# A change to a kernel

A Trainium2 kernel in raw Bass. Each change is traced through the code before it is run; then its result is given, and at the end why.

## The inputs

From the reference program:

~~~python
kernel_name = 'mk_perceiver_d4_seqx_r8_5e0c7f'
~~~

The reference program's inputs, by name, type and shape:

~~~text
x: float32 [128, 32, 128]
ctx_2048: float32 [128, 257, 256]
mask_BxS2_if0: int32 [128, 257]
L0_xattn_W_in: float32 [128, 128]
L0_xattn_b_in: float32 [128]
L0_xattn_g_res: float32 [128]
L0_xattn_g_init: float32 [256]
L0_attn_Wq: float32 [128, 128]
L0_attn_Wk: float32 [128, 32]
L0_attn_Wv: float32 [128, 32]
L0_attn_Wo: float32 [128, 128]
L0_ffn_w_q: float32 [128, 2048]
L0_ffn_bn_gamma: float32 [2048]
L0_ffn_bn_beta: float32 [2048]
L0_ffn_keys: float32 [8, 32, 2, 128]
L0_ffn_down_embed: float32 [1024, 128]
L0_ffn_up_embed: float32 [1024, 128]
L1_xattn_w_qkv: float32 [384, 128]
L1_xattn_w_proj: float32 [128, 128]
L1_xattn_b_proj: float32 [128]
L1_attn_W_in: float32 [128, 512]
L1_attn_conv_w: float32 [256, 1, 4]
L1_attn_W_x: float32 [256, 32]
L1_attn_W_dt: float32 [16, 256]
L1_attn_b_dt: float32 [256]
L1_attn_W_Bp: float32 [16, 256]
L1_attn_D_param: float32 [256]
L1_attn_W_out: float32 [256, 128]
L1_ffn_W_fc: float32 [512, 128]
L1_ffn_ln_w: float32 [512]
L1_ffn_ln_b: float32 [512]
L1_ffn_W_proj: float32 [128, 512]
L2_xattn_Wq: float32 [128, 1024]
L2_xattn_Wkv: float32 [256, 2048]
L2_xattn_null_kv: float32 [2, 64]
L2_xattn_Wout: float32 [1024, 128]
L2_xattn_ln_scale: float32 [128]
L2_xattn_ln_bias: float32 [128]
L2_attn_Wq: float32 [128, 128]
L2_attn_bq: float32 [128]
L2_attn_Wk: float32 [128, 128]
L2_attn_bk: float32 [128]
L2_attn_Wv: float32 [128, 128]
L2_attn_bv: float32 [128]
L2_attn_temperature: float32 [16, 1, 1]
L2_ffn_w1: float32 [512, 128]
L2_ffn_b1: float32 [512]
L2_ffn_w2: float32 [128, 512]
L2_ffn_b2: float32 [128]
L3_xattn_W_in: float32 [128, 128]
L3_xattn_b_in: float32 [128]
L3_xattn_g_res: float32 [128]
L3_xattn_g_init: float32 [256]
L3_attn_Wf: float32 [128, 1, 1]
L3_attn_Wi: float32 [128, 1, 1]
L3_attn_Wh: float32 [128, 1, 1]
L3_ffn_W_lin: float32 [128, 128]
L3_ffn_b_lin: float32 [128]
L3_ffn_gate_w: float32 [8, 128]
L3_ffn_left: float32 [8, 128, 4]
L3_ffn_right: float32 [8, 4, 128]
~~~

## The kernel

This version passes the check below. Parts that the changes do not touch are left out, as marked.

~~~python
from contextlib import ExitStack
import concourse.bass as bass
import numpy as np
from concourse import mybir
F32 = mybir.dt.float32
BF16 = mybir.dt.bfloat16
I32 = mybir.dt.int32
U32 = mybir.dt.uint32
ALU = mybir.AluOpType
ACT = mybir.ActivationFunctionType
X = mybir.AxisListType.X
XY = mybir.AxisListType.XY
ds = bass.ds
B, SEQ, D = 128, 32, 128
CTX, CD = 257, 256
P = 128
BT = P // SEQ
TILES = B * SEQ // P
HEADS = 16
G = 4
# ... lines 21 to 41 left out
    scale = 1.0 / np.sqrt(hd)
# ... lines 43 to 46 left out
    lag = np.where((k >= j) & (k // SEQ == j // SEQ), k - j, 0)
# ... lines 48 to 52 left out
        self.nc, self.dram, self.sems = nc, dram, []
# ... lines 54 to 60 left out
        self.psum = ctx.enter_context(nc.psum_tensor("psum", [P, 8, 512], F32))
    def c(self, name):
        return self.const[:, CONST_AT[name]:CONST_AT[name] + CONST_WIDTHS[name]]
    def sem(self, name):
        handle = self.nc.alloc_semaphore(name=name)
        self.sems.append(handle)
        return handle
# ... lines 68 to 72 left out
    def __init__(self, core, stage, name, S, bank, transposed=True, rms=False, pack=1):
        nc = core.nc
        self.core, self.nc, self.S, self.bank, self.rms, self.pack = core, nc, S, bank, rms, pack
        sb = lambda n, w: stage.enter_context(nc.sbuf_tensor(f"{name}_front_{n}_sb", [P, S, w], F32))
# ... lines 77 to 79 left out
            self.xnT = sb("xnT", P)
        self.moments, self.rstd_done, self.normed, self.turned, self.xnT_done = (
            core.sem(f"{name}_front_{n}") for n in ("moments", "rstd_done", "normed", "turned", "xnT_done"))
    def streams(self, only):
        return range(self.S) if only is None else range(only, only + 1)
    def dve_moments(self, dve, n, only=None):
        dve.drain()
        for s in self.streams(only):
            self.nc.vector.bn_stats(self.stats[:, s, :], self.core.x[:, ds(n + s, 1), :])
        dve.drain()
        for s in self.streams(only):
            self.nc.vector.bn_aggr(self.mv[:, s, :], self.stats[:, s, :]).then_inc(self.moments, 1)
    def pool_rstd(self, pool, n, only=None):
        streams = self.streams(only)
        lo, hi, count = streams[0], streams[-1] + 1, len(streams)
        var = self.mv[:, lo:hi, 1:2]
        column = lambda k: self.var[:, lo:hi, k:k + 1]
        spread_s = lambda t: t[:, :].rearrange("p (s a) -> p s a", a=1).to_broadcast([P, count, 1])
        eps, half = spread_s(self.core.eps), spread_s(self.core.half)
        pool.wait_ge(self.moments, n + hi)
        self.nc.gpsimd.tensor_tensor(column(0), var, eps, ALU.add)
        if self.rms:
            pool.drain()
            self.nc.gpsimd.tensor_tensor(column(1), column(0), eps, ALU.mult)
            pool.drain()
            self.nc.gpsimd.tensor_tensor(column(0), column(1), var, ALU.add)
        pool.drain()
        self.nc.gpsimd.tensor_tensor(self.rstd[:, lo:hi, :], column(0), half, ALU.pow).then_inc(self.rstd_done, count)
    def dve_normalise(self, dve, n, only=None):
        for s in self.streams(only):
            dve.wait_ge(self.rstd_done, n + s + 1)
            self.nc.vector.tensor_scalar(self.xn[:, s, :], self.core.x[:, ds(n + s, 1), :], self.mv[:, s, 0:1],
                                         self.rstd[:, s, :], ALU.subtract, ALU.mult).then_inc(self.normed, 1)
    def pe_transpose(self, pe, n, only=None):
        for s in self.streams(only):
            pe.wait_ge(self.normed, n + s + 1)
            self.nc.tensor.transpose(self.bank(s)[:, 0:P], self.xn[:, s, :],
                                     self.core.c("ident")).then_inc(self.turned, 1)
    def act_copy(self, act, n, only=None):
# ... lines 119 to 123 left out
def load(eng, items, sem):
    for dst, src in items:
        eng.dma_start(dst, src).then_inc(sem, 16)
    return 16 * len(items)
def add_to_x(core, t, update):
    return core.nc.vector.tensor_tensor(core.x[:, ds(t, 1), :], core.x[:, ds(t, 1), :], update, ALU.add)
def over_steps(eng, steps, step):
    with eng.Fori(0, steps - 1) as it:
        step(it, True)
    step(steps - 1, False)
# ... lines 134 to 143 left out
    nc, dram = core.nc, core.dram
    LOADS = 4
    with ExitStack() as st:
        sb = lambda n, shape, dt=F32: st.enter_context(nc.sbuf_tensor(f"start_{n}", shape, dt))
# ... lines 148 to 161 left out
        halves = sb("halves", [P, TILES])
# ... lines 163 to 259 left out
def depool_cross(core, name):
    nc, dram = core.nc, core.dram
    S, PACK = 8, 4
    with ExitStack() as st:
        sb = lambda n, shape, dt=F32: st.enter_context(nc.sbuf_tensor(f"{name}_{n}", shape, dt))
# ... lines 265 to 271 left out
        front = Front(core, st, name, S, lambda s: core.psum[:, s // PACK, s % PACK * P:s % PACK * P + P], rms=True,
                      pack=PACK)
        out = lambda u: core.psum[:, 2 + u, :].rearrange("p (s d) -> p s d", d=D)
        w_in, w_done, copied, patch_done, x_b_done, out_done, added = (core.sem(f"{name}_{n}") for n in (
            "w_in", "w_done", "copied", "patch_done", "x_b_done", "out_done", "added"))
        block = st.enter_context(nc.Block())
        U = S // PACK
# ... lines 279 to 288 left out
            def step(it, more):
                for u in range(U):
                    pool.wait_ge(out_done, it * U + u + 1)
                    nc.gpsimd.tensor_tensor(patch[:, 4 * u:4 * u + 4, :], core.ctx_n[:, ds(it * S + 4 * u, PACK), :], g4,
                                            ALU.mult).then_inc(patch_done, 1)
                for u in range(U):
                    pool.wait_ge(added, it * U + u + 1)
                    nc.gpsimd.tensor_tensor(x_b[:, 4 * u:4 * u + 4, :], core.x[:, ds(it * S + 4 * u, PACK), :], b4,
                                            ALU.add).then_inc(x_b_done, 1)
                if more:
                    front.pool_rstd(pool, (it + 1) * S)
# ... lines 300 to 312 left out
            def step(it, more):
                if more:
                    front.dve_moments(dve, (it + 1) * S)
                    dve.wait_ge(front.turned, (it + 1) * S)
                    front.dve_normalise(dve, (it + 1) * S)
                for u in range(U):
                    dve.wait_ge(out_done, (it + 1) * U + u + 1)
                    x = core.x[:, ds(it * S + 4 * u, PACK), :]
                    dve.wait_ge(x_b_done, it * U + u + 1)
                    nc.vector.tensor_tensor(x, x_b[:, 4 * u:4 * u + 4, :], out(u), ALU.add).then_inc(added, 1)
# ... lines 323 to 347 left out
    nc, dram = core.nc, core.dram
    W = 4
    with ExitStack() as st:
        sb = lambda n, shape, dt=F32: st.enter_context(nc.sbuf_tensor(f"{name}_{n}", shape, dt))
# ... lines 352 to 366 left out
        front = Front(core, st, name, W, bank_a)
# ... lines 368 to 389 left out
            def step(t, j, live):
                if live(3):
                    normalise(t - 3, (j - 3) % W)
                if live(-1):
                    front.pool_rstd(pool, t + 1 - (j + 1) % W, only=(j + 1) % W)
                if live(1):
                    mask(t - 1, (j - 1) % W)
# ... lines 397 to 400 left out
            def turn_copy(t, s):
                act.wait_ge(turned, t + 1)
                nc.scalar.copy(probT[:, s, :, :], bank_a(s).rearrange("p (b w) -> p b w", b=BT)).then_inc(probT_done, 1)
# ... lines 404 to 413 left out
            def step(t, j, live):
                if live(0):
                    front.act_copy(act, t - j, only=j)
                if live(3):
                    turn_copy(t - 3, (j - 3) % W)
                if live(0):
                    v_copy(t, j)
                if live(3):
                    mix_copy(t - 3, (j - 3) % W)
                if live(2):
                    exp(t - 2, (j - 2) % W)
# ... lines 425 to 475 left out
            def project(t, s):
                pe.wait_ge(front.xnT_done, t + 1)
                for f in range(4):
                    nc.tensor.matmul(bank_b(s)[:, f * P:(f + 1) * P], w_qk[:, f, :], front.xnT[:, s, :], start=True, stop=True)
                for b in range(BT):
                    for g in range(G):
                        last = nc.tensor.matmul(bank_a(s)[32 * g:32 * g + 32, b * 32:(b + 1) * 32],
                                                front.xnT[:, s, b * 32:(b + 1) * 32], w_v[:, g, :], start=True, stop=True)
                last.then_inc(projected, 1)
# ... lines 485 to 490 left out
            def turn(t, s):
                pe.wait_ge(normal, t + 1)
                for b in range(BT):
                    last = nc.tensor.transpose(bank_a(s)[:, b * P:(b + 1) * P],
                                               prob[:, s, b * G:(b + 1) * G, :].rearrange("p g k -> p (g k)"), core.c("ident"))
                last.then_inc(turned, 1)
# ... lines 497 to 508 left out
            def step(t, j, live):
                if live(0):
                    if live(4):
                        pe.wait_ge(added, t - 3)
                    front.pe_transpose(pe, t - j, only=j)
                if live(3):
                    turn(t - 3, (j - 3) % W)
                if live(0):
                    project(t, j)
                if live(3):
                    mix(t - 3, (j - 3) % W)
                    out(t - 3, (j - 3) % W)
                if live(1):
                    score(t - 1, (j - 1) % W)
            pe.wait_ge(w_in, 16 * (2 + G))
            pipelined(pe, W, -1, 4, step)
def product_key_experts(core, name):
    nc, dram = core.nc, core.dram
    H, K, TOP, KG = 8, 32, 8, 16
    E = K * K
    with ExitStack() as outer:
        keep = lambda n, shape, dt=F32: outer.enter_context(nc.sbuf_tensor(f"{name}_{n}", shape, dt))
# ... lines 531 to 536 left out
        S, RING = 2, 4
        sb = keep
# ... lines 539 to 545 left out
        bias = sb("bias", [P, S, H])
# ... lines 547 to 558 left out
        front = Front(core, outer, f"{name}2", S, lambda s: core.psum[:, 7, 0:P])
# ... lines 560 to 635 left out
        def _(dve):
# ... lines 637 to 641 left out
            def tops(s, groups):
                for g in groups:
                    ins = nc.vector.max(top[:, s, g, :], sims[:, s, g, :])
# ... lines 645 to 760 left out
def query_keys(core, name, w_sim, b_sim, down, up, experts_in):
    nc, dram = core.nc, core.dram
    S, KG, K = 4, 16, 32
    TOKENS = B * SEQ
    with ExitStack() as st:
        sb = lambda n, shape, dt=F32: st.enter_context(nc.sbuf_tensor(f"{name}_keys_{n}", shape, dt))
# ... lines 767 to 780 left out
        halves = sb("halves", [P, KG])
        front = Front(core, st, f"{name}1", S, None, transposed=False)
# ... lines 783 to 803 left out
        def _(dve):
# ... lines 805 to 818 left out
            for k in range(4):
                ins = nc.vector.tensor_tensor(spread_w[:, k * 512:(k + 1) * 512], w_q[:, k * 512:(k + 1) * 512],
# ... lines 821 to 871 left out
def context_attention(core, name):
    nc, dram = core.nc, core.dram
    KEYS = CTX + SEQ
    scale = 8 ** -0.5
    with ExitStack() as outer:
        keep = lambda n, shape, dt=F32: outer.enter_context(nc.sbuf_tensor(f"{name}_{n}", shape, dt))
# ... lines 878 to 883 left out
        w_in, v_sent = core.sem(f"{name}_w_in"), core.sem(f"{name}_v_sent")
# ... lines 885 to 987 left out
        def _(act):
            def exps(t, b):
                for g in range(G):
                    act.wait_ge(maxed, (t * BT + b) * G + g + 1)
                    ins = nc.scalar.activation(prob[:, b % 2, g, :], scores(g), ACT.Exp, bias=nmax[:, b % 2, g:g + 1],
                                               accum_out=total[:, b % 2, g:g + 1])
                ins.then_inc(exped, 1)
            def tile(t, before, last):
                for b in range(BT):
# ... lines 997 to 1001 left out
                    nc.scalar.copy(endT[:, b % 2, :, :], turned_end).then_inc(end_copied, 1)
            act.wait_ge(zeroed, 1)
# ... lines 1004 to 1043 left out
        def _(pe):
            def score(t, b):
                pe.wait_ge(k_in[b], (t + 1) * 16)
                pe.wait_ge(prepared, t * BT + b + 1)
                for g in range(G):
                    rows = slice(32 * g, 32 * g + 32)
                    ins = nc.tensor.matmul(scores(g), q_bd[rows, b % 2, :, :].rearrange("p j w -> p (j w)"),
                                           k_all[rows, b, :], start=True, stop=True)
                ins.then_inc(scored, 1)
            def turn(t, b):
                n = t * BT + b
                turns = lambda k: [nc.tensor.transpose(turned_bank(k)[:, g, :], prob[:, b % 2, g, k * P:(k + 1) * P],
                                                       core.c("ident")) for g in range(G)][-1]
                pe.wait_ge(copied1, n + 1)
                turns(1).then_inc(turned1, 1)
                pe.wait_ge(copied0, n + 1)
                turns(0).then_inc(turned0, 1)
                pe.wait_ge(end_copied, n + 1)
                pe.wait_ge(ended, n + 1)
                for s in range(2):
                    ins = nc.tensor.transpose(turned_end[:, s, :],
                                              end[:, b % 2, 2 * s:2 * s + 2, :].rearrange("p g k -> p (g k)"), core.c("ident"))
                ins.then_inc(turned_tail, 1)
            def project(t):
                nc.tensor.matmul(OUT, attnT[:, :], w_proj[:, :], start=True, stop=False)
                nc.tensor.matmul(OUT, core.ones[0:1, :], b_proj[:, :], start=False, stop=True).then_inc(out_done, 1)
            def mix_values(t, b, before):
# ... lines 1071 to 1086 left out
                for g in range(G):
                    ins = nc.tensor.matmul(mix(g), v_end[:, g % 2, b, g // 2, :], endT[:, b % 2, g // 2, :],
                                           start=False, stop=True)
                ins.then_inc(mixed, 1)
# ... lines 1091 to 1100 left out
            pe.sem_inc(scored, BT)
            pe.sem_inc(spread_out, 2)
            pe.sem_inc(mixed, 2)
            for done in (copied0, copied1, end_copied):
                pe.sem_inc(done, 1)
# ... lines 1106 to 1111 left out
def own_qkv(core, name, qT, kT, v, v_rows, v_sent, scale, w_in, w_proj, b_proj):
    nc, dram = core.nc, core.dram
    S, U = 8, 2
    with ExitStack() as st:
        w = st.enter_context(nc.sbuf_tensor(f"{name}_w", [D, 3 * D], F32))
        front = Front(core, st, name, S, lambda s: core.psum[:, s // 4, s % 4 * P:s % 4 * P + P], pack=4)
        made, q_done, kv_done = (core.sem(f"{name}_own_{n}") for n in ("made", "q_done", "kv_done"))
# ... lines 1119 to 1133 left out
        def _(act):
            with act.Fori(0, TILES // S) as it:
                front.act_copy(act, it * S)
                for u in range(U):
                    act.wait_ge(made, it * U + u + 1)
                    nc.scalar.activation(qT[:, ds(it * S + 4 * u, 4), :], tiles(core.psum[:, 2 + u, :]), ACT.Copy,
                                         scale=scale).then_inc(q_done, 1)
# ... lines 1141 to 1149 left out
        @block.tensor
        def _(pe):
            pe.wait_ge(w_in, 48)
            pe.sem_inc(q_done, U)
            with pe.Fori(0, TILES // S) as it:
                front.pe_transpose(pe, it * S)
                for u in range(U):
                    xnT = front.xnT[:, 4 * u:4 * u + 4, :].rearrange("p s w -> p (s w)")
                    pe.wait_ge(front.xnT_done, it * S + 4 * u + 4)
                    pe.wait_ge(q_done, it * U + u + 1)
                    nc.tensor.matmul(core.psum[:, 2 + u, :], w[:, 0:D], xnT, start=True, stop=True)
                    nc.tensor.matmul(core.psum[:, 4 + u, :], w[:, D:2 * D], xnT, start=True, stop=True)
                    for s in range(4):
                        last = nc.tensor.matmul(core.psum[:, 6 + u, s * P:(s + 1) * P], front.xnT[:, 4 * u + s, :],
                                                w[:, 2 * D:3 * D], start=True, stop=True)
# ... lines 1165 to 1343 stand in the diff
    C = H // P
    with ExitStack() as st:
        sb = lambda n, shape, dt=F32: st.enter_context(nc.sbuf_tensor(f"{name}_{n}", shape, dt))
        w_fc = sb("w_fc", [D, H])
        w_proj = sb("w_proj", [P, C, D])
        ln_w = sb("ln_w", [P, C])
        ln_b = sb("ln_b", [P, C])
        row = sb("row", [1, D])
        mass = sb("mass", [P, 2])
        limit = sb("limit", [P, 2, 2])
        low = sb("low", [P, H])
        h = sb("h", [P, S, H])
        hT = sb("hT", [P, S, C, P])
        h_stats, h_mv = sb("h_stats", [P, S, 6]), sb("h_mv", [P, S, 2])
        h_var, h_rstd = sb("h_var", [P, S, 1]), sb("h_rstd", [P, S, 1])
        bank_a = lambda s: core.psum[:, 2 * s, :]
        bank_b = lambda s: core.psum[:, 2 * s + 1, :]
        front = Front(core, st, name, S, bank_a)
        (w_in, masses, summed, w_done, row_made, row_done, wide, gelued, h_moments, h_rstd_done, h_normed, turned,
         hT_done, out_done, added) = (core.sem(f"{name}_{n}") for n in (
# ... lines 1364 to 1371 left out
        def _(pool):
            def step(it, more):
                n = it * S
                for s in range(S):
                    pool.wait_ge(h_moments, n + s + 1)
                    nc.gpsimd.tensor_tensor(h_var[:, s, :], h_mv[:, s, 1:2], core.eps[:, :], ALU.add)
                pool.drain()
                for s in range(S):
                    nc.gpsimd.tensor_tensor(h_rstd[:, s, :], h_var[:, s, :], core.half[:, :],
                                            ALU.pow).then_inc(h_rstd_done, 1)
                if more:
                    front.pool_rstd(pool, n + S)
# ... lines 1384 to 1386 left out
        def _(act):
            act.wait_ge(row_made, 1)
            nc.scalar.copy(row[:, :], core.psum[0:1, 6, 0:D]).then_inc(row_done, 1)
            with act.Fori(0, TILES // S) as it:
# ... lines 1391 to 1395 left out
                for s in range(S):
                    act.wait_ge(turned, n + s + 1)
                    nc.scalar.copy(hT[:, s, :, :], bank_a(s).rearrange("p (c w) -> p c w", c=C)).then_inc(hT_done, 1)
        @block.vector
        def _(dve):
# ... lines 1401 to 1420 left out
            def step(it, more):
                n = it * S
                for s in range(S):
                    dve.wait_ge(gelued, n + s + 1)
                    nc.vector.bn_stats(h_stats[:, s, :], h[:, s, :])
                dve.drain()
                for s in range(S):
                    nc.vector.bn_aggr(h_mv[:, s, :], h_stats[:, s, :]).then_inc(h_moments, 1)
                for s in range(S):
                    dve.wait_ge(h_rstd_done, n + s + 1)
                    nc.vector.tensor_scalar(h[:, s, :], h[:, s, :], h_mv[:, s, 0:1], h_rstd[:, s, :], ALU.subtract,
                                            ALU.mult).then_inc(h_normed, 1)
                if more:
                    front.dve_moments(dve, n + S)
                    front.dve_normalise(dve, n + S)
                for s in range(S):
                    dve.wait_ge(out_done, n + s + 1)
                    add_to_x(core, n + s, bank_b(s)[:, 0:D]).then_inc(added, 1)
# ... lines 1439 to 1442 left out
        def _(pe):
# ... lines 1444 to 1451 left out
            pe.sem_inc(added, S)
            pe.wait_ge(row_done, 1)
            with pe.Fori(0, TILES // S) as it:
                n = it * S
                front.pe_transpose(pe, n)
                for s in range(S):
                    pe.wait_ge(added, n + s + 1)
                    pe.wait_ge(front.xnT_done, n + s + 1)
                    nc.tensor.matmul(bank_b(s), front.xnT[:, s, :], w_fc[:, :], start=True, stop=True).then_inc(wide, 1)
                for s in range(S):
# ... lines 1462 to 1465 left out
                    last.then_inc(turned, 1)
# ... lines 1467 to 1472 left out
def wide_context_attention(core, name):
    with ExitStack() as outer:
        keep = lambda n, shape, dt=F32: outer.enter_context(core.nc.sbuf_tensor(f"{name}_{n}", shape, dt))
# ... lines 1476 to 1479 left out
        xnT = keep("xnT", [D, TILES, P])
# ... lines 1481 to 1485 left out
def fold_weights(core, name, m_h, u_h, w_null, v_null, last_rows):
    nc, dram = core.nc, core.dram
    F = 64
    with ExitStack() as st:
        sb = lambda n, shape, dt=F32: st.enter_context(nc.sbuf_tensor(f"{name}_{n}", shape, dt))
# ... lines 1491 to 1494 left out
        rows = sb("rows", [B, HEADS, D])
        rows_made, rows_done, rows_out = (core.sem(f"{name}_{n}") for n in ("rows_made", "rows_done", "rows_out"))
        qk_in, vo_in, diag_done, m_made, m_out, u_made, u_out, null_made = (core.sem(f"{name}_{n}") for n in (
# ... lines 1498 to 1569 left out
def transposed_tokens(core, name, xnT, w_null, null_tok):
    nc = core.nc
    S, U = 8, 2
    with ExitStack() as st:
        front = Front(core, st, name, S, lambda s: core.psum[:, s // 4, s % 4 * P:s % 4 * P + P], transposed=False, pack=4)
# ... lines 1575 to 1606 left out
def wide_attention(core, name, st, m_h, u_h, v_null, last_rows, xnT, null_tok):
    nc, dram = core.nc, core.dram
# ... lines 1609 to 1612 left out
    sb = lambda n, shape, dt=F32: st.enter_context(nc.sbuf_tensor(f"{name}_{n}", shape, dt))
# ... lines 1614 to 1636 left out
     lastT_done, mixed, mix_out, tail_in, out_done, z_copied, z_done, z_used) = (core.sem(f"{name}_{n}") for n in (
         "ln_in", "zeroed", "q_made", "q_out", "null_first", "null_rest", "scored", "maxed", "exped",
         "scaled", "turned", "probT_done", "lastT_done", "mixed", "mix_out", "tail_in", "out_done", "z_copied",
         "z_done", "z_used"))
# ... lines 1641 to 1722 left out
    def _(act):
        def exps(t, u):
            s = u % 2
            act.wait_ge(maxed, t * UNITS + u + 1)
            for g in range(2):
                ins = nc.scalar.activation(prob[:, s, g, :], scores(s)[:, g, :], ACT.Exp,
                                           bias=nmax[:, s, g:g + 1], accum_out=total[:, s, g:g + 1])
# ... lines 1730 to 1879 left out
def folded_attention(core, name):
    nc, dram = core.nc, core.dram
    S = 4
    CH = S * BT
    with ExitStack() as st:
        sb = lambda n, shape, dt=F32: st.enter_context(nc.sbuf_tensor(f"{name}_{n}", shape, dt))
# ... lines 1886 to 1889 left out
        bias = sb("bias", [P, 3 * D])
# ... lines 1891 to 1893 left out
        rows = sb("rows", [P, 2, 3, CH, SEQ])
# ... lines 1895 to 1905 left out
        front = Front(core, st, name, S, bank_a)
# ... lines 1907 to 1935 left out
                def step(it, more):
                    if more:
                        front.dve_moments(dve, (it + 1) * S)
                        dve.wait_ge(front.turned, (it + 1) * S)
                        front.dve_normalise(dve, (it + 1) * S)
                    for s in range(S):
                        dve.wait_ge(projected, it * S + s + 1)
                        nc.vector.tensor_tensor(qkv[:, ds(it * S + s, 1), :, :].rearrange("p t f d -> p (t f d)"),
                                                bank_b(s)[:, 0:3 * D], bias[:, :], ALU.add).then_inc(qkv_done, 1)
# ... lines 1945 to 2069 left out
def quantised_ffn(core, name):
    nc, dram = core.nc, core.dram
    S, H = 4, 512
    C = H // P
    ROUND = 1.5 * 2.0 ** 23
    with ExitStack() as st:
        sb = lambda n, shape, dt=F32: st.enter_context(nc.sbuf_tensor(f"{name}_{n}", shape, dt))
# ... lines 2077 to 2093 left out
        scale = sb("scale", [P, 2])
# ... lines 2095 to 2098 left out
        front = Front(core, st, name, S, bank_a, transposed=False)
# ... lines 2100 to 2120 left out
        def _(act):
            with act.Fori(0, TILES // S) as it:
# ... lines 2123 to 2126 left out
                for s in range(S):
                    act.wait_ge(wide, n + s + 1)
                    nc.scalar.activation(h[:, ds(n + s, 1), :], bank_b(s), ACT.Gelu,
                                         scale=scale[:, 0:1]).then_inc(gelued, 1)
# ... lines 2131 to 2256 left out
def min_gru(core, name):
    nc, dram = core.nc, core.dram
    S, U = 8, 2
    N = S // U * P
    with ExitStack() as st:
        sb = lambda n, shape, dt=F32: st.enter_context(nc.sbuf_tensor(f"{name}_{n}", shape, dt))
        w = sb("w", [D, 3])
        neg = sb("neg", [D, 3])
        soft = sb("soft", [P, U, 2, N])
# ... lines 2266 to 2272 left out
        bank = lambda s: core.psum[:, s // 4, s % 4 * P:s % 4 * P + P]
        front = Front(core, st, name, S, bank, pack=4)
        unit = lambda u: front.xnT[:, u * 4:u * 4 + 4, :].rearrange("p s w -> p (s w)")
        (w_in, signed, softs, diffs, gates, states, out_done) = (core.sem(f"{name}_{n}") for n in (
            "w_in", "signed", "softs", "diffs", "gates", "states", "out_done"))
# ... lines 2278 to 2307 left out
        def _(dve):
            dve.wait_ge(w_in, 16)
            nc.vector.tensor_scalar(neg[:, :], w[:, :], -1.0, None, ALU.mult)
            def step(it, more):
# ... lines 2312 to 2356 left out
def lora_experts(core, name):
    nc, dram = core.nc, core.dram
    S, E, R = 4, 8, 4
    with ExitStack() as st:
        sb = lambda n, shape, dt=F32: st.enter_context(nc.sbuf_tensor(f"{name}_{n}", shape, dt))
# ... lines 2362 to 2365 left out
        gate = sb("gate", [P, S, E])
# ... lines 2367 to 2375 left out
        front = Front(core, st, name, S, bank_a)
        (w_in, gated, shifted, exped, weighted, turned, narrowT_done, out_done) = (core.sem(f"{name}_{n}") for n in (
# ... lines 2378 to 2388 left out
        def _(act):
            with act.Fori(0, TILES // S) as it:
# ... lines 2391 to 2396 left out
                for s in range(S):
                    act.wait_ge(turned, n + s + 1)
                    nc.scalar.copy(narrowT[:, s, :], bank_a(s)[0:E * R, 0:P]).then_inc(narrowT_done, 1)
        @block.vector
        def _(dve):
            def step(it, more):
# ... lines 2403 to 2448 left out
        def _(pe):
            pe.wait_ge(w_in, 64)
            with pe.Fori(0, TILES // S) as it:
                n = it * S
                front.pe_transpose(pe, n)
                for s in range(S):
                    pe.wait_ge(front.xnT_done, n + s + 1)
                    nc.tensor.matmul(bank_a(s)[:, P:P + E + E * R], front.xnT[:, s, :], w_gate[:, :], start=True,
                                     stop=True).then_inc(gated, 1)
                for s in range(S):
                    pe.wait_ge(weighted, n + s + 1)
                    nc.tensor.transpose(bank_a(s)[0:E * R, 0:P],
                                        narrow[:, s, :, :].rearrange("p e r -> p (e r)"),
                                        core.c("ident")).then_inc(turned, 1)
# ... lines 2463 to 2468 left out
def finish(core):
    nc = core.nc
    stored = core.sem("stored")
# ... lines 2472 to 2478 left out
        core = Core(nc, dram, ctx)
# ... lines 2480 to 2499 left out
def layouts(v):
# ... lines 2501 to 2513 left out
    a["L0_ffn_w_q"] = v["L0_ffn_w_q"]
    a["L0_ffn_w_q_T"] = v["L0_ffn_w_q"].T.reshape(16, P, D).transpose(1, 0, 2)
    a["L0_ffn_keys"] = v["L0_ffn_keys"].transpose(3, 2, 0, 1).reshape(P, 16, 32)
    a["L0_ffn_gamma"] = v["L0_ffn_bn_gamma"].reshape(16, P).T
    a["L0_ffn_beta"] = v["L0_ffn_bn_beta"].reshape(16, P).T
    a["L0_ffn_down_T"] = v["L0_ffn_down_embed"].T
    a["L0_ffn_up"] = v["L0_ffn_up_embed"].reshape(8, P, D).transpose(1, 0, 2)
    a["ctx_T"] = v["ctx_2048"].transpose(0, 2, 1)
    qk_rows, v_by_half = np.split(v["L1_xattn_w_qkv"], [2 * D])
    a["L1_xattn_w_qkv_T"] = np.concatenate([qk_rows, v_by_half.reshape(2, 2, 32, D).transpose(1, 0, 2, 3).reshape(D, D)]).T
    a["L1_xattn_w_proj_T"] = v["L1_xattn_w_proj"].T
    a["L1_xattn_b_proj"] = v["L1_xattn_b_proj"].reshape(1, D)
    halves = lambda t: t.reshape(2, P, -1).transpose(1, 0, 2)
    a["L1_attn_W_in"] = v["L1_attn_W_in"].reshape(D, 4, P)
    a["L1_attn_W_x"] = halves(v["L1_attn_W_x"])
# ... lines 2529 to 2535 stand in the diff
    a["L1_ffn_W_proj_T"] = v["L1_ffn_W_proj"].T.reshape(4, P, D).transpose(1, 0, 2)
    a["L1_ffn_ln_w"] = v["L1_ffn_ln_w"].reshape(4, P).T
    a["L1_ffn_ln_b"] = v["L1_ffn_ln_b"].reshape(4, P).T
    F = 64
    heads = lambda w: w.reshape(-1, HEADS, F).transpose(2, 1, 0)
    a["L2_xattn_WqT"] = heads(v["L2_xattn_Wq"])
    a["L2_xattn_WkT"] = heads(v["L2_xattn_Wkv"][:, 0:HEADS * F])
    a["L2_xattn_WvT"] = heads(v["L2_xattn_Wkv"][:, HEADS * F:])
    a["L2_xattn_Wo"] = v["L2_xattn_Wout"].reshape(HEADS, F, D).transpose(1, 0, 2)
    a["L2_xattn_null_kv_T"] = v["L2_xattn_null_kv"].T
    a["L2_xattn_ln_scale"] = v["L2_xattn_ln_scale"].reshape(1, D)
    a["L2_xattn_ln_bias"] = v["L2_xattn_ln_bias"].reshape(1, D)
    a["L2_xattn_ctx_last_T"] = v["ctx_2048"][:, CTX - 1, :].T.reshape(2, P, B).transpose(1, 0, 2)
    a["L2_attn_Wqkv"] = np.concatenate([v[f"L2_attn_W{f}"] for f in "qkv"], axis=1)
# ... lines 2550 to 2567 left out
    dram = {k: nc.dram_tensor(f"{k}_dram", a.shape, mybir.dt.from_np(a.dtype), kind="ExternalInput").ap()
            for k, a in arrays.items()}
# ... lines 2570 to 2573 left out
~~~

## The check

Each version is built for the chip and then run in the instruction-level simulator with its race detector on. The run must end, and the outputs must be finite and agree with the reference within bounds. A version can fail by a data race, a semaphore race, a deadlock, NaN or inf, wrong values, a read of memory that it has not written, or a refusal by the build. The simulator fills memory that was never written with NaN and refuses most reads of bytes that still belong to an earlier tile.

## Change 1, to the kernel above

~~~diff
--- before.py
+++ after.py
@@ -1165,179 +1165,207 @@
                     last.then_inc(made, 1)
 def gated_scan(core, name):
     nc, dram = core.nc, core.dram
-    V, W, C, N = 2, 4, 2, 512
-    S = V * W
-    R = 16
+    W, C, N, R = 4, 2, 512, 16
+    STEPS = TILES // W
+    TAPS = 4
+    TOP = 1.0
     with ExitStack() as st:
         sb = lambda n, shape, dt=F32: st.enter_context(nc.sbuf_tensor(f"{name}_{n}", shape, dt))
         w_in = sb("w_in", [D, 2 * C, P])
-        w_x = sb("w_x", [P, C, 2 * R])
-        w_dt = sb("w_dt", [2 * R, C, P])
-        w_bp = sb("w_bp", [2 * R, C, P])
+        taps = sb("taps", [D, TAPS, C, P])
+        w_u = sb("w_u", [D, TAPS, C, P])
+        w_x = sb("w_x", [P, C, G, 2 * R])
+        w_low = sb("w_low", [P, P])
         w_out = sb("w_out", [P, C, D])
-        taps = sb("taps", [P, C, 4])
         b_dt = sb("b_dt", [P, C])
+        below = sb("below", [P, C])
         skip = sb("skip", [P, C])
-        conv = sb("conv", [P, V, C, N])
-        u = sb("u", [P, V, C, N])
-        z = sb("z", [P, V, C, N])
-        low = sb("low", [2 * R, V, N])
-        soft = sb("soft", [P, V, C, N])
-        dt = sb("dt", [P, V, C, N])
-        ub = sb("ub", [P, V, C, N])
-        y = sb("y", [P, V, C, N])
-        bank = lambda v, k: core.psum[:, 4 * v + k, :]
-        in_bank = (1, 2, 3, 0)
-        b_bank = (3, 0)
-        front = Front(core, st, name, S, lambda s: bank(s // W, 0)[:, s % W * P:(s % W + 1) * P], transposed=False)
-        xnT = sb("xnT", [D, V, N])
-        (wts_in, zeroed, in_done, conv_first, conv_done, u_done, low_made, low_done, dt_made, b_made, soft_done, y_done,
-         out_done) = (core.sem(f"{name}_{n}") for n in (
-             "wts_in", "zeroed", "in_done", "conv_first", "conv_done", "u_done", "low_made", "low_done", "dt_made",
-             "b_made", "soft_done", "y_done", "out_done"))
-        z_made, z_out, dt_read, added = (core.sem(f"{name}_{n}") for n in ("z_made", "z_out", "dt_read", "added"))
+        u = sb("u", [P, 3, C, N])
+        z = sb("z", [P, 3, C, N])
+        low = sb("low", [P, 2, N])
+        soft = sb("soft", [P, 2, C, N])
+        ub = sb("ub", [P, C, N])
+        y = sb("y", [P, 2, C, N])
+        xnT = sb("xnT", [D, 2, N])
+        x_bank, low_bank = core.psum[:, 0, :], core.psum[:, 1, :]
+        u_bank, z_bank, dt_bank = (lambda c, k=k: core.psum[:, k + c, :] for k in (2, 4, 6))
+        front = Front(core, st, name, W, lambda s: x_bank[:, s * P:(s + 1) * P], transposed=False)
+        (cleared, wts_in, scaled, u_made, u_done, z_made, z_done, low_made, low_done, dt_made, b_made, soft_in, soft_done,
+         ub_done, y_done, out_done, added) = (core.sem(f"{name}_{n}") for n in (
+             "cleared", "wts_in", "scaled", "u_made", "u_done", "z_made", "z_done", "low_made", "low_done", "dt_made",
+             "b_made", "soft_in", "soft_done", "ub_done", "y_done", "out_done", "added"))
         block = st.enter_context(nc.Block())
         seqs = lambda t: t.rearrange("p (b t) -> p b t", t=SEQ)
-        STEPS = TILES // S
+        within = lambda t: 0 <= t < STEPS
         @block.sync
         def _(sp):
-            sp.wait_ge(zeroed, 1)
-            load(sp, [(w_in[:, :, :], dram[f"{name}_W_in"]), (w_x[:, :, :], dram[f"{name}_W_x"]),
-                      (w_dt[0:R, :, :], dram[f"{name}_W_dt"]), (w_bp[R:2 * R, :, :], dram[f"{name}_W_Bp"]),
-                      (w_out[:, :, :], dram[f"{name}_W_out"]), (taps[:, :, :], dram[f"{name}_conv_w"]),
+            load(sp, [(w_in[:, :, :], dram[f"{name}_W_in"]),
+                      (taps[:, :, :, :].rearrange("p a c w -> p (a c w)"), dram[f"{name}_taps"].to_broadcast([D, TAPS * C * P])),
+                      (w_out[:, :, :], dram[f"{name}_W_out"]),
                       (b_dt[:, :], dram[f"{name}_b_dt"]), (skip[:, :], dram[f"{name}_D_param"])], wts_in)
+            load(sp, [(w_x[:, :, g, :], dram[f"{name}_W_x"]) for g in range(G)], wts_in)
+            sp.wait_ge(cleared, 1)
+            for c in range(C):
+                load(sp, [(w_low[32 * c:32 * c + R, :], dram[f"{name}_W_dt"][:, c, :]),
+                          (w_low[64 + 32 * c + R:96 + 32 * c, :], dram[f"{name}_W_Bp"][:, c, :])], wts_in)
+        WEIGHTS = 16 * (5 + G + 2 * C)
         @block.gpsimd
         def _(pool):
-            nc.gpsimd.memset(w_dt[:, :, :], 0.0)
-            nc.gpsimd.memset(w_bp[:, :, :], 0.0).then_inc(zeroed, 1)
-            with pool.Fori(0, STEPS) as it:
-                front.pool_rstd(pool, it * S)
+            nc.gpsimd.memset(w_low[:, :], 0.0).then_inc(cleared, 1)
+            front.pool_rstd(pool, 0)
+            pool.wait_ge(wts_in, WEIGHTS)
+            for a in range(TAPS):
+                nc.gpsimd.tensor_tensor(w_u[:, a, :, :], w_in[:, 0:C, :], taps[:, a, :, :], ALU.mult)
+            nc.gpsimd.tensor_scalar(below[:, :], b_dt[:, :], -1.0, TOP, ALU.mult, ALU.add).then_inc(scaled, 1)
+            for t in range(1, STEPS):
+                front.pool_rstd(pool, t * W)
         @block.scalar
         def _(act):
-            act.wait_ge(wts_in, 128)
-            with act.Fori(0, STEPS) as it:
-                for v in range(V):
-                    act.wait_ge(front.turned, it * S + (v + 1) * W)
-                    nc.scalar.copy(xnT[:, v, :], bank(v, 0)).then_inc(front.xnT_done, 1)
-                n = it * V * C
-                for v in range(V):
-                    for c in range(C):
-                        act.wait_ge(in_done, n + v * C + c + 1)
-                        nc.scalar.activation(conv[:, v, c, :], bank(v, 1 + c), ACT.Copy,
-                                             scale=taps[:, c, 3:4]).then_inc(conv_first, 1)
-                for v in range(V):
-                    act.wait_ge(z_made, it * V + v + 1)
-                    for c in range(C):
-                        ins = nc.scalar.activation(z[:, v, c, :], bank(v, in_bank[C + c]), ACT.Silu)
-                    ins.then_inc(z_out, 1)
-                for v in range(V):
-                    for c in range(C):
-                        act.wait_ge(conv_done, n + v * C + c + 1)
-                        nc.scalar.activation(u[:, v, c, :], conv[:, v, c, :], ACT.Silu).then_inc(u_done, 1)
-                for v in range(V):
-                    act.wait_ge(low_made, it * V + v + 1)
-                    nc.scalar.copy(low[:, v, :], bank(v, 0)[0:2 * R, :]).then_inc(low_done, 1)
-                for v in range(V):
-                    for c in range(C):
-                        act.wait_ge(dt_read, n + v * C + c + 1)
-                        nc.scalar.activation(soft[:, v, c, :], bank(v, 1 + c), ACT.Abs, bias=b_dt[:, c:c + 1])
+            def turn_copy(t):
+                act.wait_ge(front.turned, (t + 1) * W)
+                nc.scalar.copy(xnT[:, t % 2, :], x_bank).then_inc(front.xnT_done, 1)
+            def low_copy(t):
+                act.wait_ge(low_made, t + 1)
+                nc.scalar.copy(low[:, t % 2, :], low_bank).then_inc(low_done, 1)
+            def shortfall(t):
+                if t >= 2:
+                    act.wait_ge(y_done, t - 1)
+                for c in range(C):
+                    act.wait_ge(dt_made, t * C + c + 1)
+                    nc.scalar.activation(soft[:, t % 2, c, :], dt_bank(c), ACT.Relu, scale=-1.0,
+                                         bias=below[:, c:c + 1]).then_inc(soft_in, 1)
+            def softplus(t):
+                both = soft[:, t % 2, :, :]
+                nc.scalar.activation(both, both, ACT.Exp, scale=-1.0, bias=TOP)
                 act.drain()
-                for v in range(V):
-                    nc.scalar.activation(soft[:, v, :, :], soft[:, v, :, :], ACT.Exp, scale=-1.0)
-                act.drain()
-                for v in range(V):
-                    nc.scalar.activation(soft[:, v, :, :], soft[:, v, :, :], ACT.Ln, bias=1.0).then_inc(soft_done, 1)
+                nc.scalar.activation(both, both, ACT.Ln, bias=1.0).then_inc(soft_done, 1)
+            def gates(t):
+                if t >= 3:
+                    act.wait_ge(y_done, t - 2)
+                for c in range(C):
+                    act.wait_ge(u_made, t * C + c + 1)
+                    nc.scalar.activation(u[:, t % 3, c, :], u_bank(c), ACT.Silu).then_inc(u_done, 1)
+                for c in range(C):
+                    act.wait_ge(z_made, t * C + c + 1)
+                    nc.scalar.activation(z[:, t % 3, c, :], z_bank(c), ACT.Silu).then_inc(z_done, 1)
+            act.wait_ge(scaled, 1)
+            for t in range(-1, STEPS + 2):
+                if within(t - 2):
+                    shortfall(t - 2)
+                if within(t - 1):
+                    low_copy(t - 1)
+                if within(t + 1):
+                    turn_copy(t + 1)
+                if within(t - 2):
+                    softplus(t - 2)
+                if within(t):
+                    gates(t)
         @block.vector
         def _(dve):
-            dve.wait_ge(wts_in, 128)
-            def step(it, more):
-                n = it * V * C
-                for v in range(V):
-                    for tap in range(3):
-                        lag = 3 - tap
-                        for c in range(C):
-                            if tap == 0:
-                                dve.wait_ge(conv_first, n + v * C + c + 1)
-                            nc.vector.scalar_tensor_tensor(
-                                seqs(conv[:, v, c, :])[:, :, lag:], seqs(bank(v, 1 + c))[:, :, 0:SEQ - lag],
-                                taps[:, c, tap:tap + 1], seqs(conv[:, v, c, :])[:, :, lag:], ALU.mult, ALU.add)
-                        dve.drain()
-                    dve.sem_inc(conv_done, C)
-                for v in range(V):
-                    for c in range(C):
-                        dve.wait_ge(dt_made, n + v * C + c + 1)
-                        nc.vector.tensor_scalar(dt[:, v, c, :], bank(v, 1 + c), b_dt[:, c:c + 1], 0.0,
-                                                ALU.add, ALU.max).then_inc(dt_read, 1)
-                    for c in range(C):
-                        dve.wait_ge(b_made, n + v * C + c + 1)
-                        nc.vector.tensor_tensor(ub[:, v, c, :], u[:, v, c, :], bank(v, b_bank[c]), ALU.mult)
-                    dve.drain()
-                if more:
-                    front.dve_moments(dve, (it + 1) * S)
-                    front.dve_normalise(dve, (it + 1) * S)
-                for v in range(V):
-                    dve.wait_ge(soft_done, it * V + v + 1)
-                    nc.vector.tensor_tensor(dt[:, v, :, :], dt[:, v, :, :], soft[:, v, :, :], ALU.add)
-                    dve.drain()
-                    nc.vector.tensor_scalar(dt[:, v, :, :], dt[:, v, :, :], 1e-4, 1.0, ALU.max, ALU.min)
-                    dve.drain()
-                    nc.vector.tensor_scalar(dt[:, v, :, :], dt[:, v, :, :], -1.0, 1.0, ALU.mult, ALU.add)
-                    dve.drain()
-                    nc.vector.memset(dt[:, v, :, :].rearrange("p c (b t) -> p (c b) t", t=SEQ)[:, :, 0:1], 0.0)
-                    dve.drain()
-                    for c in range(C):
-                        nc.vector.tensor_tensor_scan(y[:, v, c, :], dt[:, v, c, :], ub[:, v, c, :], 0.0, ALU.mult, ALU.add)
-                    dve.drain()
-                    for c in range(C):
-                        nc.vector.scalar_tensor_tensor(y[:, v, c, :], u[:, v, c, :], skip[:, c:c + 1], y[:, v, c, :],
-                                                       ALU.mult, ALU.add)
-                    dve.drain()
-                    nc.vector.tensor_tensor(y[:, v, :, :], y[:, v, :, :], z[:, v, :, :], ALU.mult).then_inc(y_done, 1)
-                for v in range(V):
-                    dve.wait_ge(out_done, it * V + v + 1)
-                    x = core.x[:, ds(it * S + v * W, W), :]
-                    nc.vector.tensor_tensor(x, x, bank(v, 3).rearrange("p (t w) -> p t w", w=D),
-                                            ALU.add).then_inc(added, 1)
+            def driven(t):
+                for c in range(C):
+                    dve.wait_ge(b_made, t * C + c + 1)
+                    ins = nc.vector.tensor_tensor(ub[:, c, :], u[:, t % 3, c, :], u_bank(c), ALU.mult)
+                    ins.then_inc(ub_done, 1)
+            def scan(t):
+                a, out = soft[:, t % 2, :, :], y[:, t % 2, :, :]
+                dve.wait_ge(soft_done, t + 1)
+                nc.vector.tensor_scalar(a, a, 1e-4, 1.0, ALU.max, ALU.min)
+                dve.drain()
+                nc.vector.tensor_scalar(a, a, -1.0, 1.0, ALU.mult, ALU.add)
+                dve.drain()
+                nc.vector.memset(a.rearrange("p c (b t) -> p (c b) t", t=SEQ)[:, :, 0:1], 0.0)
+                dve.drain()
+                for c in range(C):
+                    nc.vector.tensor_tensor_scan(out[:, c, :], a[:, c, :], ub[:, c, :], 0.0, ALU.mult, ALU.add)
+                dve.drain()
+                for c in range(C):
+                    nc.vector.scalar_tensor_tensor(out[:, c, :], u[:, t % 3, c, :], skip[:, c:c + 1], out[:, c, :],
+                                                   ALU.mult, ALU.add)
+                dve.drain()
+                dve.wait_ge(z_done, (t + 1) * C)
+                nc.vector.tensor_tensor(out, out, z[:, t % 3, :, :], ALU.mult).then_inc(y_done, 1)
+            def add(t):
+                dve.wait_ge(out_done, t + 1)
+                x = core.x[:, t * W:(t + 1) * W, :]
+                nc.vector.tensor_tensor(x, x, x_bank.rearrange("p (t w) -> p t w", w=D), ALU.add).then_inc(added, 1)
             front.dve_moments(dve, 0)
             front.dve_normalise(dve, 0)
-            over_steps(dve, STEPS, step)
+            dve.wait_ge(wts_in, WEIGHTS)
+            for t in range(-1, STEPS + 4):
+                if within(t - 4):
+                    add(t - 4)
+                if within(t - 2):
+                    driven(t - 2)
+                if within(t + 2):
+                    front.dve_moments(dve, (t + 2) * W)
+                    dve.wait_ge(front.turned, (t + 2) * W)
+                    front.dve_normalise(dve, (t + 2) * W)
+                if within(t - 2):
+                    scan(t - 2)
         @block.tensor
         def _(pe):
-            pe.wait_ge(wts_in, 128)
-            pe.sem_inc(added, V)
-            with pe.Fori(0, STEPS) as it:
-                n = it * V * C
-                front.pe_transpose(pe, it * S)
-                for v in range(V):
-                    pe.wait_ge(added, it * V + v + 1)
-                    pe.wait_ge(front.xnT_done, it * V + v + 1)
-                    for m in range(2 * C):
-                        ins = nc.tensor.matmul(bank(v, in_bank[m]), w_in[:, m, :], xnT[:, v, :], start=True, stop=True)
-                        if m < C:
-                            ins.then_inc(in_done, 1)
-                    ins.then_inc(z_made, 1)
-                for v in range(V):
-                    pe.wait_ge(z_out, it * V + v + 1)
-                    pe.wait_ge(u_done, n + v * C + C)
+            def reduce(t):
+                pe.wait_ge(u_done, (t + 1) * C)
+                for c in range(C):
+                    last = nc.tensor.matmul(low_bank, w_x[:, c, :, :].rearrange("p g r -> p (g r)"), u[:, t % 3, c, :],
+                                            start=(c == 0), stop=(c == C - 1))
+                last.then_inc(low_made, 1)
+            def turn(t):
+                if t >= 5:
+                    pe.wait_ge(added, t - 4)
+                front.pe_transpose(pe, t * W)
+            def convolve(t):
+                pe.wait_ge(front.xnT_done, t + 1)
+                if t >= 2:
+                    pe.wait_ge(ub_done, (t - 1) * C)
+                for c in range(C):
+                    for lag in range(TAPS):
+                        last = nc.tensor.matmul(seqs(u_bank(c))[:, :, lag:], w_u[:, TAPS - 1 - lag, c, :],
+                                                seqs(xnT[:, t % 2, :])[:, :, 0:SEQ - lag], start=(lag == 0),
+                                                stop=(lag == TAPS - 1))
+                    last.then_inc(u_made, 1)
+            def gate(t):
+                for c in range(C):
+                    nc.tensor.matmul(z_bank(c), w_in[:, C + c, :], xnT[:, t % 2, :], start=True, stop=True).then_inc(z_made, 1)
+            def widen(t):
+                pe.wait_ge(low_done, t + 1)
+                if t >= 1:
+                    pe.wait_ge(soft_in, t * C)
+                if t + 1 < STEPS:
+                    pe.wait_ge(u_done, (t + 2) * C)
+                for c in range(C):
+                    rows = slice(32 * c, 32 * c + 32)
+                    nc.tensor.matmul(dt_bank(c), w_low[rows, :], low[rows, t % 2, :], start=True, stop=True).then_inc(dt_made, 1)
+                for c in range(C):
+                    rows = slice(64 + 32 * c, 96 + 32 * c)
+                    nc.tensor.matmul(u_bank(c), w_low[rows, :], low[rows, t % 2, :], start=True, stop=True).then_inc(b_made, 1)
+            def project(t):
+                pe.wait_ge(y_done, t + 1)
+                for k in range(W):
                     for c in range(C):
-                        last = nc.tensor.matmul(bank(v, 0)[0:2 * R, :], w_x[:, c, :], u[:, v, c, :], start=(c == 0),
-                                                stop=(c == C - 1))
-                    last.then_inc(low_made, 1)
-                for v in range(V):
-                    pe.wait_ge(low_done, it * V + v + 1)
-                    for c in range(C):
-                        nc.tensor.matmul(bank(v, 1 + c), w_dt[:, c, :], low[:, v, :], start=True,
-                                         stop=True).then_inc(dt_made, 1)
-                    for c in range(C):
-                        nc.tensor.matmul(bank(v, b_bank[c]), w_bp[:, c, :], low[:, v, :], start=True,
-                                         stop=True).then_inc(b_made, 1)
-                for v in range(V):
-                    pe.wait_ge(y_done, it * V + v + 1)
-                    for t in range(W):
-                        for c in range(C):
-                            last = nc.tensor.matmul(bank(v, 3)[:, t * P:(t + 1) * P], y[:, v, c, t * P:(t + 1) * P],
-                                                    w_out[:, c, :], start=(c == 0), stop=(c == C - 1))
-                    last.then_inc(out_done, 1)
+                        last = nc.tensor.matmul(x_bank[:, k * P:(k + 1) * P], y[:, t % 2, c, k * P:(k + 1) * P],
+                                                w_out[:, c, :], start=(c == 0), stop=(c == C - 1))
+                last.then_inc(out_done, 1)
+            pe.wait_ge(wts_in, WEIGHTS)
+            pe.wait_ge(scaled, 1)
+            for t in range(-1, STEPS + 3):
+                if within(t - 1):
+                    reduce(t - 1)
+                if within(t + 1):
+                    turn(t + 1)
+                if within(t):
+                    convolve(t)
+                if within(t - 3):
+                    if t + 1 < STEPS:
+                        pe.wait_ge(front.xnT_done, t + 2)
+                    project(t - 3)
+                if within(t):
+                    if t >= 1:
+                        pe.wait_ge(z_done, t * C)
+                    gate(t)
+                if within(t - 1):
+                    widen(t - 1)
 def ternary_ffn(core, name):
     nc, dram = core.nc, core.dram
     S, H = 4, 512
@@ -2529,7 +2557,7 @@
     a["L1_attn_W_dt"] = v["L1_attn_W_dt"].reshape(16, 2, P)
     a["L1_attn_W_Bp"] = v["L1_attn_W_Bp"].reshape(16, 2, P)
     a["L1_attn_W_out"] = halves(v["L1_attn_W_out"])
-    a["L1_attn_conv_w"] = halves(v["L1_attn_conv_w"].reshape(2 * P, 4))
+    a["L1_attn_taps"] = v["L1_attn_conv_w"].reshape(2 * P, 4).T.reshape(1, 4 * 2 * P)
     a["L1_attn_b_dt"] = v["L1_attn_b_dt"].reshape(2, P).T
     a["L1_attn_D_param"] = v["L1_attn_D_param"].reshape(2, P).T
     a["L1_ffn_W_fc_T"] = v["L1_ffn_W_fc"].T
~~~

### Trace

1. Hunk by hunk.
 - Header: `W, C, N, R = 4, 2, 512, 16`, `STEPS` = 32/4 = 8, `TAPS`, `TOP`.
 - Buffers: new `taps`, `w_u`, `w_low`, `below`; `w_x` in four copies; `u`, `z` in three slots; `soft`, `low`, `y`, `xnT` in two; `ub` in one.
 - PSUM: `x_bank` is bank 0, `low_bank` 1, `u_bank` 2-3, `z_bank` 4-5, `dt_bank` 6-7.
 - Sync and Pool: new loads into `wts_in`; `cleared`, `scaled`.
 - ScalarE: `shortfall`, `low_copy`, `turn_copy`, `softplus`, `gates`, unrolled from t=-1 to 9.
 - VectorE: `driven`, `scan`, `add`, t=-1 to 11.
 - TensorE: `reduce`, `turn`, `convolve`, `project`, `gate`, `widen`, t=-1 to 10.
 - Layouts: `L1_attn_conv_w` becomes `L1_attn_taps`.

2. Weights. Loads number 5, then G = 4, then 2·2 = 4: 13·16 = 208, and `WEIGHTS = 16 * (5 + G + 2 * C)` is 208. Every wait is for the full total, so the shared semaphore is sound. `w_low` is zeroed before `cleared`; its rows 0-15 and 32-47 take W_dt, 80-95 and 112-127 take W_Bp. `low_bank` holds four 32-row copies, dt half then B half, so the pairing agrees. Closed.

3. Taps. `reshape(2 * P, 4).T.reshape(1, ...)` puts tap a of channel c·128+w at a·256+c·128+w, matching `taps[:, a, c, w]`. `w_u[:, TAPS - 1 - lag, c, :]` is tap 3-lag, as the old `lag = 3 - tap`. Lag 0 with start covers the whole bank; lags 1 to 3 accumulate onto columns already written. Pool multiplies SBUF by SBUF, and `scaled` follows; ScalarE and TensorE wait for it. Closed.

4. Arithmetic of the step size. `soft` = relu(1 - x), with x the biased value; Exp with scale -1 and bias 1 gives exp(min(x, 1)); Ln with bias 1 gives softplus(min(x, 1)). For x ≥ 1 that is 1.313, clamped to 1 as before. Values agree.

5. Space. `u` and `z` take 12 KiB each; `soft` and `y` 8 each; `low`, `ub`, `xnT`, `taps`, `w_u` 4 each; the rest is small: about 65 KiB. The old seven buffers of 8 KiB plus `low` and `xnT` made 64 KiB and a front twice as wide. There is no growth.

6. Row tiles in `widen`: K = 32 at partitions 0, 32, 64, 96 write banks 6, 7, 2, 3. The Trainium skill warns of different row tiles writing one bank at once; here each has its own bank. Closed.

7. Deadlock? At middle t=4, TensorE `turn(5)` waits `added` 1 (VectorE `add(0)`, iteration 4), which needs `out_done` 1 from `project(0)` in TensorE iteration 3. `convolve(4)` waits `ub_done` 6, from `driven(2)` in VectorE iteration 4, which needs `widen(2)` of TensorE iteration 3. `project(1)` waits `y_done` 2, from VectorE iteration 3. `widen(3)` waits `u_done` 10, from `gates(4)`, which waits `y_done` 2. Every dependency points to the same trip earlier in order or to an earlier trip. Start: VectorE t=-1 waits `turned` 4, given by `turn(0)` after `scaled`; Pool reaches `scaled` after `rstd(0)`. No cycle.

8. Does ScalarE order `shortfall` before `softplus`? `shortfall` writes `soft[:, t % 2, c, :]` with `.then_inc(soft_in, 1)`; `softplus` opens with `nc.scalar.activation(both, both, ACT.Exp, ...)`. The old Abs was followed by `act.drain()`; that drain has gone, and only the one between Exp and Ln remains. ScalarE never waits on `soft_in`. In middle trips `low_copy` and `turn_copy` stand between, but their waits on `low_made` and `turned` do not follow from this trip's `soft_in`. At t=9 neither runs, and Exp is right behind Relu. The Trainium skill says same-engine program order does not make a read after write safe without a wait; its measurement is on VectorE, and for ScalarE on an accumulator output used as the next scale. So an unordered read after write is likely to be reported here.

9. Bank 0, steady trips. Its uses in trip t are `turn(t+1)`, `turn_copy(t+1)`, `project(t-3)`, then `add(t-3)` in VectorE trip t+1. `turn` waits `added, t - 4` for its own argument, so `turn(6)` waits `added` 2, that is `add(1)`, the last output there. `project` is behind `pe.wait_ge(front.xnT_done, t + 2)`. Closed while turns exist, up to t=6.

10. Bank 0 at the tail: what protects the earlier output once no `turn` runs? At t=7 `turn(8)` is out of range, so `project(4)` overwrites `project(3)`'s result with only `y_done` 5. However, `convolve(7)` stands before it and waits `ub_done` 12, from `driven(5)`, issued on VectorE after `add(3)` in trip 7; VectorE is strict FIFO. That trip is covered.

11. At t=8 `convolve` no longer runs either. TensorE does `reduce(7)` (waits `u_done` 16) and then `project(5)`, where `if t + 1 < STEPS` is false, leaving `pe.wait_ge(y_done, 6)`. `y_done` 6 comes from `scan(5)` at the end of VectorE trip 7. `add(4)`, which reads bank 0 holding `project(4)`, is issued only in VectorE trip 8, after `scan(5)`. Could `u_done` 16 imply `add(4)`? `gates(7)` waits `y_done` 5 and `u_made`, both reached without `add(4)`. Nothing waits `added` 5. Both `project(5)` and `add(4)` become ready at about the same moment.

12. The same follows at t=9 (`project(6)` against `add(5)`, with `y_done` 7 from trip 8) and at t=10 (`project(7)` against `add(6)`). These are a TensorE write and a VectorE read in the same bank and partitions with no order. The Trainium skill describes that as a bank collision, with wrong reads.

13. Other slots, briefly. `z` and `u` have three slots: `gates(t)` waits `y_done` t-2, the finished `scan(t-3)`. `soft` waits `y_done` t-1. `xnT[t % 2]` is protected because `turn(t+1)` follows `gate(t-1)` on TensorE. `low_bank` and `dt_bank` are protected by `low_done` and `soft_in`. All close.

14. Weighing. The build and the waits resolve, and the values are right by intent. Two unordered pairs remain: Relu to Exp in `soft` on ScalarE, met from the first `softplus`, and the certain missing order on bank 0 in trips 8 to 10. Both are data races, and the forecast is a data race.

Verdict before the run: it fails with a data race (chance of passing: 5 in 100).

### Result

The version failed with a data race.

~~~text
PsumBankConflict: PSUM bank conflict (core 0): PE WRITE(psum) and the earlier Activation READ(psum) both use PSUM bank 0, partitions 0-31, and nothing orders them: the earlier instruction is Activation instruction #1877 and engine PE is only synchronized with Activation instructions through #1876.
Prior Instruction I-6117 : ACT TensorCopy wait:S[L1_attn_front_turned]>=4 out=[dt.float32@L1_attn_xnT_set:[[1024, 128], [1, 512]]] in=[dt.float32@psum_set:[[4096, 128], [1, 512]]]  update:S[L1_attn_front_xnT_done]++1
Current Instruction I-6614 :  PE Matmult wait:S[L1_attn_front_normed]>=5 out=[dt.float32@psum_set:[[4096, 128], [1, 128]]] in=[dt.float32@const_set:[[488, 128], [1, 128]], dt.float32@L1_attn_front_xn_sb_set:[[512, 128], [1, 128]]] start_tensor_calc=True stop_tensor_calc=True is_transpose=True tile_size=(128, 128) tile_position=(0, 0)  update:S[L1_attn_front_turned]++1
~~~

## Trying a fix

TensorE #I-6614 writes bank 0 after `front_normed` reaches 5: this is the first transpose of `turn(1)`. ScalarE #I-6117, waiting for `turned` 4, is `turn_copy(0)`, still reading that bank. VectorE waits for `turned` 4, not for `xnT_done`, before normalising tile 4, so `normed` 5 does not prove the copy. The new `turn` omits this order; `project` first waits `xnT_done` 5 in trip 3, leaving turns 1 to 4 open, which step 9 overlooked. `turn(t)` must wait for copy t-1. The same slip stands at the tail: `project(5)` to `project(7)` lack the previous `added` (steps 11 and 12), and `widen(7)` overwrites `u_bank` without `ub_done` 14, since `convolve(8)` is absent. Step 8's missing drain before Exp is restored. Waits inside these functions cover all trips.

~~~diff
--- before.py
+++ after.py
@@ -1237,4 +1237,5 @@
             def softplus(t):
                 both = soft[:, t % 2, :, :]
+                act.drain()
                 nc.scalar.activation(both, both, ACT.Exp, scale=-1.0, bias=TOP)
                 act.drain()
@@ -1313,4 +1314,6 @@
                 last.then_inc(low_made, 1)
             def turn(t):
+                if t >= 1:
+                    pe.wait_ge(front.xnT_done, t)
                 if t >= 5:
                     pe.wait_ge(added, t - 4)
@@ -1333,4 +1336,5 @@
                 if t >= 1:
                     pe.wait_ge(soft_in, t * C)
+                    pe.wait_ge(ub_done, t * C)
                 if t + 1 < STEPS:
                     pe.wait_ge(u_done, (t + 2) * C)
@@ -1342,4 +1346,6 @@
                     nc.tensor.matmul(u_bank(c), w_low[rows, :], low[rows, t % 2, :], start=True, stop=True).then_inc(b_made, 1)
             def project(t):
+                if t >= 1:
+                    pe.wait_ge(added, t)
                 pe.wait_ge(y_done, t + 1)
                 for k in range(W):
~~~

Each transpose now follows the preceding copy, each projection the preceding add, and the last `widen` follows `driven(6)`. No buffer or count changes. The new risk is a deadlock: `turn(t)` needs a copy from the preceding ScalarE trip, while `project(t)` and `widen(t)` need VectorE work at the start of their trip, whose inputs TensorE issued earlier. No cycle appears. A further fault in left-out front lines or in the values remains possible, but passing is likely. Chance of passing: 86 in 100.

The patched version passed the check.

The run confirms the four added orders together, none alone; a chip run was not made. The patch cures the fault; whether the check needs the added `act.drain()`, the run does not show. "leaving turns 1 to 4 open" is false: only `turn(1)` was. From trip 1, `reduce(t - 1)` waits `u_done` from `gates(t - 1)`, issued after `turn_copy(t)`.

## Why change 1 failed

The deciding rule is that two engines on one PSUM bank and the same 32-partition quadrant need an order; the message and the Trainium skill's PSUM page give it. Before the change, `pe.wait_ge(front.xnT_done, it * V + v + 1)` stood before the matmuls, ahead of the next trip's transposes. That page says a TensorE write overlapping a ScalarE read raises an error and spoils the read, so a chip run could end so (not run).

The trace in hindsight. The outcome was reached by a wrong cause. Step 9 decided it: "Closed while turns exist" is false, because it tested `added` and `project` but not `turn_copy(0)` against `turn(1)`, which precedes `convolve(0)`'s wait. Step 14's "Two unordered pairs remain" is false too: the reported pair makes at least three. Step 13's "All close" left out `u_bank`: `widen(7)` has no `convolve(8)` ahead of it, so nothing orders its write of banks 2 and 3 after the read by `driven(6)`; in the patched version `pe.wait_ge(ub_done, t * C)` supplies that order.

Steps 8, 11 and 12 recount correctly, but the message settles none of their pairs. The patched version has neither doubt: it drains before Exp, and `project(t)` waits `added, t`, so `project(5)` follows `add(4)`.

To carry over. When a rotation through one PSUM bank is software-pipelined, check each access against every earlier access by another engine to the same quadrants of that bank, the copy included. Do so on the first and last trips too, where a stage that carries the order in the other trips may not run.
